# A change to a kernel

A Trainium2 kernel in raw Bass. Each change is traced through the code before it is run; then its result is given, and at the end why.

## The inputs

From the reference program:

~~~python
kernel_name = 'mk_seq_postln_d1_jaxref_r4_63a783'
_drawn_inputs = setup_inputs
def setup_inputs(seed: int=0):
    np.random.seed(seed)
    _w = jnp.asarray
    def _L0_attn_setup():
        import jax, jax.numpy as jnp
        import numpy as np
        import math
        D_MODEL = 256
        NHEAD = 16
        FACTOR = 5
        key = jax.random.key(seed)
        ks = jax.random.split(key, 9)
        d = D_MODEL
        s = 1.0 / math.sqrt(d)
        x = jax.random.normal(ks[0], (2, 512, d), dtype=jnp.float32)
        Wq = jax.random.normal(ks[1], (d, d), dtype=jnp.float32) * s
        bq = jnp.zeros((d,), dtype=jnp.float32)
        Wk = jax.random.normal(ks[2], (d, d), dtype=jnp.float32) * s
        bk = jnp.zeros((d,), dtype=jnp.float32)
        Wv = jax.random.normal(ks[3], (d, d), dtype=jnp.float32) * s
        bv = jnp.zeros((d,), dtype=jnp.float32)
        Wo = jax.random.normal(ks[4], (d, d), dtype=jnp.float32) * s
        bo = jnp.zeros((d,), dtype=jnp.float32)
        return {'x': x, 'Wq': Wq, 'bq': bq, 'Wk': Wk, 'bk': bk, 'Wv': Wv, 'bv': bv, 'Wo': Wo, 'bo': bo}
    _L0_attn_in = _L0_attn_setup()
    def _L0_ffn_setup():
        import jax, jax.numpy as jnp
        import numpy as np
        DIM = 256
        HIDDEN = 768
        SCALE = 1.0 / 127.0
        def _dequant(w_int, dtype):
            return w_int.astype(dtype) * jnp.asarray(SCALE, dtype)
        key = jax.random.key(seed)
        k_x, k_g, k_u, k_d = jax.random.split(key, 4)
        x = jax.random.normal(k_x, (4, 512, DIM), dtype=jnp.float32)
        w_gate = jax.random.randint(k_g, (HIDDEN, DIM), -127, 128, dtype=jnp.int32)
        w_up = jax.random.randint(k_u, (HIDDEN, DIM), -127, 128, dtype=jnp.int32)
        w_down = jax.random.randint(k_d, (DIM, HIDDEN), -127, 128, dtype=jnp.int32)
        return {'x': x, 'w_gate': w_gate, 'w_up': w_up, 'w_down': w_down}
    _L0_ffn_in = _L0_ffn_setup()
    _d = {'L0_attn_x': _L0_attn_in['x'], 'L0_attn_Wq': _L0_attn_in['Wq'], 'L0_attn_bq': _L0_attn_in['bq'], 'L0_attn_Wk': _L0_attn_in['Wk'], 'L0_attn_bk': _L0_attn_in['bk'], 'L0_attn_Wv': _L0_attn_in['Wv'], 'L0_attn_bv': _L0_attn_in['bv'], 'L0_attn_Wo': _L0_attn_in['Wo'], 'L0_attn_bo': _L0_attn_in['bo'], 'L0_ffn_w_gate': _L0_ffn_in['w_gate'], 'L0_ffn_w_up': _L0_ffn_in['w_up'], 'L0_ffn_w_down': _L0_ffn_in['w_down']}
    _x0 = _d['L0_attn_x']
    _d['L0_attn_x'] = jax.random.normal(jax.random.fold_in(jax.random.key(seed), 1), (16, 512, 256), dtype=_x0.dtype)
    del _x0
    return _d
def setup_inputs(seed=0):
    import zlib
    import numpy as np
    out = dict(_drawn_inputs(seed))
    spreads = {'L0_attn_bq': (0.0, 0.1),
     'L0_attn_bk': (0.0, 0.1),
     'L0_attn_bv': (0.0, 0.1),
     'L0_attn_bo': (0.0, 0.1)}
    factors = {}
    for name, (base, spread) in spreads.items():
        noise = np.random.default_rng([zlib.crc32(name.encode()), seed]).standard_normal(out[name].shape)
        drawn = base * np.exp(spread * noise) if base else spread * noise
        out[name] = jnp.asarray(drawn.astype(out[name].dtype))
    for name, factor in factors.items():
        out[name] = (out[name] * factor).astype(out[name].dtype)
    return out
~~~

## The kernel

This version passes the check below. Parts that the changes do not touch are left out, as marked.

~~~python
from contextlib import ExitStack
import numpy as np
import concourse.bass as bass
from concourse import mybir
B, L, DM = 16, 512, 256
H, D = 16, 16
HID = 768
TOP = 31
P = 128
C = DM // P
NT = L // P
HG = P // 32
NG = H // HG
NF = HID // P
# ... lines 15 to 17 left out
HALF = P // D
# ... lines 19 to 29 left out
BLOCKS = 4
BW = L // BLOCKS
RANKS = 16
TINY = 1.0e-30
COUNT0 = 1
AIMED = 2
COUNT1 = 3
BELOW = 4
# ... lines 38 to 63 stand in the diff
BF16 = mybir.dt.bfloat16
ALU = mybir.AluOpType
ACT = mybir.ActivationFunctionType
AX = mybir.AxisListType
def due(lag, n, first, rest):
# ... lines 69 to 87 stand in the diff
            uses.append(("down", DOWN_SLOTS[n]))
    return uses
def score_place(j):
# ... lines 91 to 95 left out
def counts(first, rest, upto=(TILES, None)):
    have = [0, 0]
    for n in range(TILES):
        for use in uses_of(n, first, rest):
# ... lines 100 to 106 left out
def place(b, n, what, part, first, rest):
    k = BANKS[n, (what, part)]
    have = counts(first, rest, (n, (what, part)))[k]
    if first:
        return k, PROLOGUE_COUNT[k] + have
    return k, (b - 1) * BATCH_COUNT[k] + (PROLOGUE_COUNT[k] + FIRST_COUNT[k] + have)
def tile_place(part):
    return part % 2, part // 2
def build(nc, xT, x, wqT, wkT, wvT, woT, bq, bk, bv, bo, wgT, wuT, wdT, ident_in, blocks_in, heads_in, ranks_in, out):
    with ExitStack() as ctx:
# ... lines 117 to 129 left out
        ranks = sb("ranks", [P, RANKS])
# ... lines 131 to 151 left out
        gram = sb("gram", [P, P], F32R)
        quad = sb("quad", [P, L], F32R)
        nmean = sb("nmean", [P, NT * HALF])
        msq = sb("msq", [P, NT * HALF])
        var = sb("var", [P, NT * HALF])
        varc = sb("varc", [P, NT * HALF])
        sd0 = sb("sd0", [P, NT * HALF])
        sd1 = sb("sd1", [P, NT * HALF])
        sd2 = sb("sd2", [P, NT * HALF])
        rsd = sb("rsd", [P, NT * HALF])
# ... lines 162 to 177 left out
        x1T = [sb(f"x1T{i}", [P, C, L], F32R) for i in range(2)]
        th = sb("th", [P, L])
# ... lines 180 to 189 left out
        s1 = sb("s1", [P, RING])
        cand = sb("cand", [P, CANDS, BLOCKS, 8])
        left = sb("left", [P, 2, BLOCKS * 8])
        best = sb("best", [P, 2, PAIR, RANKS])
        other = sb("other", [P, PAIR, RANKS])
        picked = sb("picked", [P, PAIR, RANKS])
        hidden = sb("hidden", [P, PAIR])
# ... lines 197 to 206 left out
        bench = [ps(f"bench{i}", [P, L]) for i in range(2)]
# ... lines 208 to 210 left out
        x_loaded = sem("x_loaded")
# ... lines 212 to 215 left out
        ready = [sem(f"ready{i}") for i in range(2)]
        taken = [sem(f"taken{i}") for i in range(2)]
# ... lines 218 to 222 left out
        sd_done = sem("sd_done")
# ... lines 224 to 230 left out
        dve_step = sem("dve_step")
# ... lines 232 to 248 left out
        x1_done = sem("x1_done")
        x1T_copied = sem("x1T_copied")
        x1T_split = sem("x1T_split")
        th_done = sem("th_done")
        h_done = sem("h_done")
        out_done = sem("out_done")
# ... lines 255 to 262 left out
        def _(sp):
# ... lines 264 to 269 left out
            def stack(h):
                r, at = h % HALF, h % 2 * 4 * D
                src = slice(r * D, (r + 1) * D)
                for i, (q, k) in enumerate(((hi[0], hi[1]), (hi[0], lo[1]), (lo[0], hi[1]), (lo[0], lo[1]))):
                    to = slice(at + i * D, at + (i + 1) * D)
                    sp.dma_start(QS[to, h // 2, :].bitcast(F32), q[src, :].bitcast(F32)).then_inc(stacked[h], 16)
                    sp.dma_start(KS[to, h // 2, :].bitcast(F32), k[src, :].bitcast(F32)).then_inc(stacked[h], 16)
            load_xT(0)
            sp.dma_start(ranks[:, :], ranks_in).then_inc(w_loaded, 16)
# ... lines 279 to 287 left out
            def steps(b, first, last):
                if not first:
                    wait_apart(sp, stored, b * 16)
                    load_x(b - 1)
                wait_apart(sp, lo_done, b * 4 + 4)
                for h in range(HALF, H):
# ... lines 294 to 300 stand in the diff
                    wait_apart(sp, lo_done, b * 4 + 6)
                    for h in range(HALF):
                        wait_apart(sp, st_done, b * TILES + NT * (h + 1))
                        stack(h)
                if not first:
                    wait_apart(sp, out_done, b * NT)
# ... lines 307 to 311 left out
            wait_apart(sp, stored, B * 16)
            load_x(B - 1)
            sp.wait_ge(out_done, B * NT)
            store(B - 1)
            sp.wait_ge(stored, 16 * (B + 1))
            sp.wait_ge(xT_loaded, 16 * (B + 1))
        @block.scalar
        def _(act):
# ... lines 320 to 346 left out
            def copy_values(g2, at):
                k, use = at
                act.wait_ge(ready[k], use + 1)
                both = bench[k][:, :].rearrange("p (n g h d) -> p n g h d", n=NT, g=2, h=HG)
                for g in range(2):
                    cp = nc.scalar.activation(V[:, :, 2 * g2 + g, 0:HG * VW].rearrange("p n (h v) -> p n h v", h=HG)[:, :, :, 0:D],
                                              both[:, :, g, :, :], ACT.Copy)
                    cp.then_inc(v_copied if g == 0 else taken[k], 1)
            def copy_flags(b, n, first, at):
# ... lines 356 to 360 left out
                nc.scalar.activation(flag_i[0:1, g % 2, 0:PAIR + 1], bench[k][0:1, 0:PAIR + 1], ACT.Copy).then_inc(taken[k], 1)
# ... lines 362 to 371 left out
            def count_second(T, n, first):
# ... lines 373 to 376 left out
                nc.scalar.activation(above[:, j % 4, :], S[:, score_place(j)[0], :], ACT.Sign, bias=nt1[:, j % 8:j % 8 + 1],
                                     accum_out=s1[:, j % RING:j % RING + 1]).then_inc(cnt1_done, 1)
            def exponentials(T, n, first):
                j = (n - EXPO) % TILES
                act.wait_ge(st_done, T - EXPO + 1)
# ... lines 382 to 393 stand in the diff
                    at = {use: place(b, n - 1, *use, first, rest) for use in uses}
                    if n % 16 == GROUP % 16 and due(GROUP, n, first, rest):
                        act.wait_ge(pv_done, T - PV)
                        nc.scalar.activation(ctxr[:, :], ctxT_ps[:, :], ACT.Copy).then_inc(raw_copied, 1)
                    if due(EXPO, n, first, rest):
                        exponentials(T, n, first)
                    for what, part in uses:
                        k, use = at[what, part]
                        if what in ("q", "k"):
                            split_high("qk".index(what), 1 if n < 32 else 0, (k, use), b + 1)
# ... lines 404 to 410 stand in the diff
                            act.wait_ge(ready[k], use + 1)
                            if part:
                                act.wait_ge(h_done, (b - 1) * NF + part)
                            nc.scalar.activation(th[:, :], bench[k][:, :], ACT.Tanh, scale=0.5 * DEQ).then_inc(th_done, 1)
                        if what == "up":
                            act.wait_ge(ready[k], use + 1)
                            nc.scalar.activation(ups[:, :], bench[k][:, :], ACT.Copy, scale=0.5 * DEQ * DEQ).then_inc(taken[k], 1)
                        if what in ("ctx_t", "x1_t"):
                            act.wait_ge(ready[k], use + 1)
                            dst, done = (ctxT, taken[k]) if what == "ctx_t" else (x1T[0], x1T_copied)
                            nc.scalar.activation(dst[:, :, part * 2 * P:(part + 1) * 2 * P]
                                                 .rearrange("p c (n t) -> p n c t", n=2),
                                                 bench[k][:, :].rearrange("p (n c t) -> p n c t", n=2, c=C),
                                                 ACT.Copy).then_inc(done, 1)
                    if due(COUNT0, n, first, rest):
# ... lines 426 to 447 stand in the diff
                for c in range(C):
                    mm = nc.tensor.matmul(bench[k][:, :], wqk[what][:, c, hb * P:(hb + 1) * P], xTs[:, c, :],
                                          start=(c == 0), stop=(c == C - 1))
                return mm
            def keys(k):
# ... lines 453 to 469 left out
            def project_values(g2, k):
                w = 2 * HG * D
                for t in range(NT):
                    o = bench[k][:, t * w:(t + 1) * w]
                    for c in range(C):
                        mm = nc.tensor.matmul(o, xTs[:, c, t * P:(t + 1) * P], wv[:, c, g2 * w:(g2 + 1) * w],
                                              start=(c == 0), stop=(c == C - 1))
                return mm
# ... lines 478 to 488 left out
            def below(T, n, first):
                j = (n - BELOW) % TILES
                (r, rows), q = stacks(j // NT), j % NT * P
                Y = Y_ps[j % 2]
                pe.wait_ge(cnt1_done, T - BELOW + 1)
                if not (first and n < BELOW + 2):
                    pe.wait_ge(blocks_done, T - BELOW - 1)
                nc.tensor.matmul(Y[:, :], nbig[:, :], ones_b[:, :], start=True, stop=False)
                nc.tensor.matmul(Y[:, :], nbig[:, :], above[:, j % 4, :], start=False, stop=False)
                nc.tensor.matmul(Y[:, :], QS[rows, r, q:q + P], KS[rows, r, :], start=False, stop=True,
                                 tile_position=(rows.start, 0)).then_inc(below_done, 1)
# ... lines 500 to 513 left out
            def values(T, n, b, first):
# ... lines 515 to 517 left out
                if j % 16 == 1 and not (first and n == PV + 1):
                    pe.wait_ge(raw_copied, b * NG + (n - PV) // 16)
                pe.wait_ge(exp_done, T - PV + 1)
# ... lines 521 to 527 left out
            def turn_context(G, k):
                pe.wait_ge(raw_copied, G)
                for n in range(NT):
# ... lines 531 to 537 stand in the diff
                for a in range(2):
                    for c in range(C):
                        tr = nc.tensor.transpose(bench[k][:, (a * C + c) * P:(a * C + c + 1) * P], src(a, c), ident[:, :])
# ... lines 541 to 549 left out
            def widen(w, f, k):
                for c in range(C):
                    for part in range(2):
                        mm = nc.tensor.matmul(bench[k][:, :], w[:, c, f * P:(f + 1) * P], x1T[part][:, c, :],
                                              start=(c + part == 0), stop=(c + part == C))
                return mm
            def narrow(t, k):
                for f in range(NF):
                    mm = nc.tensor.matmul(bench[k][:, 0:DM], hT[:, f, t * P:(t + 1) * P], wd[:, f, :],
# ... lines 559 to 565 stand in the diff
                for what, part in uses_of(n, first, rest):
                    k, use = place(b, n, what, part, first, rest)
                    pe.wait_ge(taken[k], use)
                    if what == "turn":
                        mm = turn_context(b * NG + n // 16 - 1, k)
# ... lines 571 to 577 stand in the diff
                        mm = project("qk".index(what), 1 if n < 32 else 0, k)
                    if what == "keys":
                        pe.wait_ge(hi_done, b * 4 + (4 if n < 32 else 6))
                        mm = keys(k)
# ... lines 582 to 587 left out
                    if what == "sums":
                        taken_up("quad", b, n, first)
                        mm = row_sums(k)
                    if what == "ctx_t":
                        pe.wait_ge(ctx_taken, b * NG)
# ... lines 593 to 599 stand in the diff
                        pe.wait_ge(x1_done, b * NT)
                        mm = turn_rows(lambda a, c: xs[:, 2 * part + a, c * P:(c + 1) * P], k)
# ... lines 602 to 608 stand in the diff
                        mm = widen(wu, part, k)
                    if what == "down":
                        pe.wait_ge(h_done, b * NF)
                        mm = narrow(part, k)
                    mm.then_inc(ready[k], 1)
# ... lines 614 to 623 stand in the diff
                        values(T, n, b, first)
                    on_bench(b, n, first, rest)
            pe.wait_ge(consts_done, 1)
# ... lines 627 to 629 left out
            for i, what in enumerate(PROLOGUE):
                k, use = tile_place(i)
                if use:
                    pe.wait_ge(taken[k], use)
# ... lines 634 to 638 left out
                if what == "gram":
                    pe.wait_ge(taken[0], 2)
                    mm = gram_matrix(k)
                if what == "quad":
                    pe.wait_ge(taken[1], 2)
                    mm = quadratic(k)
# ... lines 645 to 652 stand in the diff
            pe.wait_ge(taken[0], PROLOGUE_COUNT[0] + FIRST_COUNT[0])
            for c in range(C):
                nc.tensor.matmul(bench[0][0:1, 0:DM], bvc[:, c:c + 1], wo[:, c, :], start=(c == 0), stop=False)
            nc.tensor.matmul(bench[0][0:1, 0:DM], ones[:, 0:1], brow[:, :],
# ... lines 657 to 663 left out
        def _(dve):
            steps = [0]
            def mark(ins):
                ins.then_inc(dve_step, 1)
                steps[0] += 1
                return steps[0]
            def split_low(what, hb, splits, at):
                k, use = at
                dve.wait_ge(ready[k], use + 1)
# ... lines 673 to 675 left out
                nc.vector.scalar_tensor_tensor(out=lo[what][:, :], in0=bench[k][:, :], scalar=bqk[what][:, hb:hb + 1],
                                               in1=hi[what][:, :].bitcast(F32),
                                               op0=ALU.add, op1=ALU.subtract).then_inc(lo_done, 1)
                dve.wait_ge(lo_done, splits)
                dve.nop(nofuse=True).then_inc(taken[k], 1)
            def head_gram(at):
                k, use = at
                dve.wait_ge(ready[k], use + 1)
                nc.vector.tensor_tensor(gram[:, :], bench[k][:, 0:P], blk[:, :], ALU.mult).then_inc(taken[k], 1)
            def quadratic_terms(at):
                k, use = at
# ... lines 687 to 718 stand in the diff
                if not (first and n < ago):
                    dve.wait_ge(mask_done, T - ago + 1)
                nc.vector.tensor_scalar(S[:, at, :], S_ps[n % 2][:, :], 1.0, None, ALU.mult, op1=ALU.max,
                                        accum_out=rmax[:, n % RING:n % RING + 1]).then_inc(s_copied, 1)
            def aim(T, n):
# ... lines 724 to 726 left out
                nc.vector.tensor_scalar(nt1[:, j % 8:j % 8 + 1], s0[:, j % 8:j % 8 + 1], nb[:, hb, col:col + 1],
                                        na[:, hb, col:col + 1], ALU.mult, op1=ALU.add).then_inc(aimed_done, 1)
# ... lines 729 to 736 left out
            def sort_step(T, n, step):
# ... lines 738 to 744 left out
                if step == 1:
                    dve.wait_ge(dve_step, sorted_to[0])
                    sorted_to[0] = mark(nc.vector.match_replace(out=left[:, a, :], in_to_replace=b[:, 0:8], in_values=c,
                                                                imm_value=GONE))
# ... lines 749 to 769 stand in the diff
                                               op0=ALU.max, op1=ALU.is_gt,
                                               accum_out=flag[:, c, PAIR:PAIR + 1]).then_inc(flag_done, 1)
            def general(j):
                at, i = score_place(j)[0], j % RING
# ... lines 774 to 787 left out
            def check(n, at):
                k, use = at
                g = (n - CHECK) // PAIR
                c = g % 2
                wait_apart(dve, taken[k], use + 1)
                some = dve.value_load(flag_i[0:1, c, PAIR:PAIR + 1], min_val=0, max_val=PAIR * P)
                with dve.If(some > 0):
                    for t in range(PAIR):
                        flagged = dve.value_load(flag_i[0:1, c, t:t + 1], min_val=0, max_val=P)
                        with dve.If(flagged > 0):
                            general((g * PAIR + t) % TILES)
                dve.nop(nofuse=True).then_inc(thr_done, 1)
            def normalise(grp, G, at):
                k, use = at
                turned = bench[k][:, :].rearrange("p (h t v) -> p t h v", h=HG, t=NT)
                dve.wait_ge(ready[k], use + 1)
                nc.vector.reciprocal(rden[:, :, :], turned[:, :, :, D]).then_inc(rden_done, 1)
                dve.wait_ge(rden_done, G)
                nc.vector.tensor_tensor(ctxs[:, :, grp * HG:(grp + 1) * HG, :], turned[:, :, :, 0:D],
                                        rden[:, :, :].unsqueeze(3).to_broadcast([P, NT, HG, D]),
# ... lines 808 to 819 stand in the diff
                for t in tiles:
                    wait_apart(dve, stats_done, (b - 1) * 2 * NT + i * NT + t + 1)
                    nc.vector.bn_aggr(mv[:, t, :], stats[:, t, :]).then_inc(mv_done, 1)
            def slots(b, first, rest):
                dve.drain()
# ... lines 825 to 837 stand in the diff
                        if blocking:
                            top_of_block(T, n, i)
                    if due(AIMED, n, first, rest):
                        aim(T, n)
                    for what, part in uses:
                        k, use = at[what, part]
                        if what in ("q", "k"):
                            w = "qk".index(what)
                            split_low(w, 1 if n < 32 else 0, b * 4 + (2 if n < 32 else 4) + w + 1, (k, use))
                        if what == "gram":
# ... lines 848 to 879 stand in the diff
            nc.vector.memset(ones_b[:, :], 1.0)
            nc.vector.memset(onesc[:, :], 1.0)
# ... lines 882 to 885 left out
            nc.vector.tensor_scalar(nbig[:, :], ident[:, :], -BIG, None, ALU.mult).then_inc(consts_done, 1)
            split_low(0, 0, 1, tile_place(0))
            split_low(1, 0, 2, tile_place(1))
# ... lines 889 to 895 stand in the diff
            slots(B, False, True)
        @block.gpsimd
        def _(pool):
            def cut(b, T, n, first):
                j = (n - MASK) % TILES
                h, t, r = j // NT, j % NT, j % RING
                if j % PAIR == 0:
                    wait_apart(pool, thr_done, b * NP + (n - MASK) // PAIR + 1)
                if t == 0:
                    if not (first and n < MASK + MASKS * NT):
                        wait_apart(pool, st_done, T - MASK - (MASKS - 1) * NT)
                nc.gpsimd.tensor_scalar(mask[:, h % MASKS, t, :], S[:, score_place(j)[0], :], thr[:, r:r + 1], mb[:, r:r + 1], ALU.is_lt,
                                        op1=ALU.add).then_inc(mask_done, 1)
            def first_thresholds(G, hb):
                wait_apart(pool, sd_done, G + 1)
                n0 = G * 4
                nc.gpsimd.tensor_scalar(zsd[:, :], sd2[:, :], -Z / 2, None, ALU.mult).then_inc(stat_step, 1)
                nc.gpsimd.tensor_scalar(asd[:, :], sd2[:, :], -(Z2 + BETA * (L / 2 - EXPECTED)) / 2, None,
                                        ALU.mult).then_inc(stat_step, 1)
                nc.gpsimd.tensor_scalar(nb[:, hb, :], sd2[:, :], -BETA / 4, None, ALU.mult).then_inc(stat_step, 1)
                wait_apart(pool, stat_step, n0 + 2)
                nc.gpsimd.tensor_tensor(nt0[:, hb, :], zsd[:, :], nmean[:, :], ALU.add).then_inc(stat_step, 1)
                wait_apart(pool, stat_step, n0 + 4)
                nc.gpsimd.tensor_tensor(na[:, hb, :], nmean[:, :], asd[:, :], ALU.add).then_inc(stat_done, 1)
            def layer_norm(b, i):
                n = (b - 1) * 2 + i
                wait_apart(pool, mv_done, (n + 1) * NT)
                nc.gpsimd.tensor_scalar(veps[:, :], mv[:, :, 1], EPS, None, ALU.add).then_inc(ln_step, 1)
# ... lines 924 to 926 left out
                nc.gpsimd.tensor_tensor(mrstd[:, :], mv[:, :, 0], rstd[:, :], ALU.mult).then_inc(mrstd_done, 1)
                wait_apart(pool, mrstd_done, 2 * n + 1)
                nc.gpsimd.tensor_scalar(shift[:, :], mrstd[:, :], -1.0, None, ALU.mult).then_inc(mrstd_done, 1)
            def slots(b, first, rest):
                for n in range(TILES):
                    T = b * TILES + n
# ... lines 933 to 940 stand in the diff
                        if what == "up":
# ... lines 942 to 947 stand in the diff
            pool.wait_ge(pool_consts, 1)
            pool.nop(nofuse=True).then_inc(stored, 16)
            first_thresholds(0, 0)
            pool.wait_ge(ffn_loaded, 16 * 5)
            for i, w in enumerate((wg, wu)):
                nc.gpsimd.tensor_scalar(w[:, :, :].rearrange("p c n -> p (c n)"),
                                        hT[:, 3 * i:3 * i + 3, :].rearrange("p a n -> p (a n)").bitcast(I32), 1.0, None,
                                        ALU.mult).then_inc(deq_done, 1)
            nc.gpsimd.tensor_scalar(wd[:, :, :], wd[:, :, :].bitcast(I32), DEQ, None, ALU.mult).then_inc(deq_done, 1)
# ... lines 957 to 962 left out
def kernel(L0_attn_x, L0_attn_Wq, L0_attn_bq, L0_attn_Wk, L0_attn_bk, L0_attn_Wv, L0_attn_bv, L0_attn_Wo,
# ... lines 964 to 966 left out
    laid_out = {
# ... lines 968 to 975 left out
        "ranks": np.tile(2 * (TOP - np.arange(1, RANKS + 1, dtype=np.float32)) - L, (P, 1)),
# ... lines 977 to 979 left out
    for name in _INS:
        a = np.ascontiguousarray(laid_out[name])
        arrays[f"in_{name}"] = a
        args.append(nc.dram_tensor(f"in_{name}", a.shape, mybir.dt.from_np(a.dtype), kind="ExternalInput").ap())
# ... lines 984 to 987 left out
~~~

## The check

Each version is built for the chip and then run in the instruction-level simulator with its race detector on. The run must end, and the outputs must be finite and agree with the reference within bounds. A version can fail by a data race, a semaphore race, a deadlock, NaN or inf, wrong values, a read of memory that it has not written, or a refusal by the build. The simulator fills memory that was never written with NaN and refuses most reads of bytes that still belong to an earlier tile.

## Change 1, to the kernel above

~~~diff
--- before.py
+++ after.py
@@ -38,26 +38,31 @@
 BLOCK = 5
 SORT = 6
 PICK = 14
-CHECK = 15
-MASK = 15
-TURNED = 21
-EXPO = 22
-PV = 23
-GROUP = 39
+PICKED = 15
+THRESHOLD = 16
+CHECK = 17
+MASK = 17
+TURNED = 23
+EXPO = 24
+PV = 25
+GROUP = 41
 RING = 32
 S_PLACES = 22
 MASKS = 4
 CANDS = 16
 PAIR = 2 * NT
 NP = H // 2
-FLAGS, TURN = PICK % PAIR, GROUP % 16
-HALF_USES = {20: "q", 21: "k", 24: "keys", 25: "gram", 26: "quad", 28: "sums", 29: "v"}
-CTX_T, OUT_PROJ, X1_T = 27, (30, 31), 36
-FFN_SLOTS = {40: 0, 42: 1, 44: 2, 47: 3, 49: 4, 51: 5}
-DOWN_SLOTS = {54: 0, 55: 1, 57: 2, 58: 3}
-PROLOGUE = ("q", "k", "keys", "gram", "quad", "sums", "v")
-X1_AT, OUT_AT = OUT_PROJ[1] + 4, 62
-LN_SLOTS = {OUT_PROJ[1] + 2: 0, 60: 1}
+FLAGS, TURN = THRESHOLD % PAIR, GROUP % 16
+HALF_USES = {4: "v", 11: "q", 12: "k", 13: "keys", 14: "gram", 15: "quad", 17: "sums",
+             26: "v", 33: "q", 34: "k", 35: "keys", 36: "gram", 37: "quad", 56: "sums"}
+VALUES_AT = (4, 26)
+CTX_T, OUT_PROJ, X1_T = (27, 28), (30, 31), (38, 39)
+FFN_SLOTS = {43: 0, 45: 1, 47: 2, 50: 3, 52: 4, 54: 5}
+DOWN_SLOTS = {58: 0, 59: 1, 60: 2, 61: 3}
+PROLOGUE = ("q", "k", "keys", "gram", "quad", "sums")
+LN_SLOTS = {34: 0, 63: 1}
+X1_SLOTS = {36: (0, 1), 37: (2, 3)}
+OUT_SLOTS = {1: (0, 1), 2: (2, 3)}
 F32 = mybir.dt.float32
 F32R = mybir.dt.float32r
 I32 = mybir.dt.int32
@@ -69,19 +74,19 @@
     return (n >= lag and not rest) or (n < lag and not first)
 def uses_of(n, first, rest):
     uses = []
-    if n % PAIR == FLAGS and due(PICK, n, first, rest):
+    if n % PAIR == FLAGS and due(THRESHOLD, n, first, rest):
         uses.append(("flags", 0))
     if n % 16 == TURN and due(GROUP, n, first, rest):
         uses.append(("turn", 0))
-    if n % 32 in HALF_USES and not rest:
-        uses.append((HALF_USES[n % 32], 0))
+    if n in HALF_USES and not rest:
+        uses.append((HALF_USES[n], 0))
     if not first:
-        if n == CTX_T:
-            uses += [("ctx_t", 0), ("ctx_t", 1)]
+        if n in CTX_T:
+            uses.append(("ctx_t", CTX_T.index(n)))
         if n in OUT_PROJ:
             uses.append(("out_proj", OUT_PROJ.index(n)))
-        if n == X1_T:
-            uses += [("x1_t", 0), ("x1_t", 1)]
+        if n in X1_T:
+            uses.append(("x1_t", X1_T.index(n)))
         if n in FFN_SLOTS:
             uses += [("gate", FFN_SLOTS[n]), ("up", FFN_SLOTS[n])]
         if n in DOWN_SLOTS:
@@ -294,7 +299,7 @@
                     if not first:
                         wait_apart(sp, st_done, (b - 1) * TILES + NT * (h + 1))
                     stack(h)
-                k, use = place(b, 29, "v", 0, first, False)
+                k, use = place(b, VALUES_AT[1], "v", 0, first, False)
                 wait_apart(sp, ready[k], use + 1)
                 load_xT(b if last else b + 1)
                 if not last:
@@ -382,12 +387,12 @@
                 if not (first and n < EXPO + 4):
                     act.wait_ge(pv_done, T - EXPO - 3)
                 nc.scalar.activation(PT[:, j % 4, :], ST_ps[:, :], ACT.Exp, scale=SCALE).then_inc(exp_done, 1)
-            def normalised(b, i, done):
+            def normalised(b, i, tiles, done):
                 act.wait_ge(mrstd_done, (b - 1) * 4 + 2 * i + 2)
-                for t in range(NT):
+                for t in tiles:
                     nc.scalar.activation(xs[:, t, :], xs[:, t, :], ACT.Identity, bias=shift[:, t:t + 1],
                                          scale=rstd[:, t:t + 1]).then_inc(done, 1)
-            def slots(b, first, rest):
+            def slots(b, first, rest, finish):
                 for n in range(TILES):
                     T = b * TILES + n
                     uses = uses_of(n - 1, first, rest) if n else []
@@ -404,7 +409,7 @@
                         if what == "keys":
                             copy_keys((k, use))
                         if what == "v":
-                            copy_values(1 if n < 32 else 0, (k, use))
+                            copy_values(VALUES_AT.index(n - 1), (k, use))
                         if what == "flags":
                             copy_flags(b, n, first, (k, use))
                         if what == "gate":
@@ -426,22 +431,23 @@
                         count_first(T, n, b, first)
                     if due(COUNT1, n, first, rest):
                         count_second(T, n, first)
-                    if not first and n == X1_AT:
-                        normalised(b, 0, x1_done)
-                    if not first and n == OUT_AT:
-                        normalised(b, 1, out_done)
+                    if not first and n in X1_SLOTS:
+                        normalised(b, 0, X1_SLOTS[n], x1_done)
+                    if finish and n in OUT_SLOTS:
+                        normalised(b - 1, 1, OUT_SLOTS[n], out_done)
             act.wait_ge(consts_done, 1)
             act.wait_ge(w_loaded, 16 * N_W)
             split_high(0, 0, tile_place(0), None)
             split_high(1, 0, tile_place(1), None)
             copy_keys(tile_place(2))
-            copy_values(0, tile_place(6))
-            slots(0, True, False)
+            slots(0, True, False, False)
             act.wait_ge(brow_done, 1)
             nc.scalar.activation(brow[:, :], bench[0][0:1, 0:DM], ACT.Copy).then_inc(brow_copied, 1)
-            with act.Fori(1, B) as b:
-                slots(b, False, False)
-            slots(B, False, True)
+            slots(1, False, False, False)
+            with act.Fori(2, B) as b:
+                slots(b, False, False, True)
+            slots(B, False, True, True)
+            normalised(B, 1, range(NT), out_done)
         @block.tensor
         def _(pe):
             def project(what, hb, k):
@@ -531,7 +537,7 @@
                     tr = nc.tensor.transpose(bench[k][:, n * P:(n + 1) * P], ctxr[:, n * P:(n + 1) * P], ident[:, :])
                 return tr
             def sum_flags(b, n, k):
-                g = (n - PICK) // PAIR
+                g = (n - THRESHOLD) // PAIR
                 pe.wait_ge(flag_done, b * NP + g + 1)
                 return nc.tensor.matmul(bench[k][0:1, 0:PAIR + 1], onesc[:, :], flag[:, g % 2, :], start=True, stop=True)
             def turn_rows(src, k):
@@ -559,7 +565,7 @@
                                           start=(f == 0), stop=(f == NF - 1))
                 return mm
             def taken_up(what, b, n, first):
-                at = next(m for m in range(n, -1, -1) if HALF_USES.get(m % 32) == what)
+                at = next(m for m in range(n, -1, -1) if HALF_USES.get(m) == what)
                 k, use = place(b, at, what, 0, first, False)
                 pe.wait_ge(taken[k], use + 1)
             def on_bench(b, n, first, rest):
@@ -571,7 +577,7 @@
                     if what == "flags":
                         mm = sum_flags(b, n, k)
                     if what == "v":
-                        mm = project_values(1 if n < 32 else 0, k)
+                        mm = project_values(VALUES_AT.index(n), k)
                     if what in ("q", "k"):
                         if what == "q" and n > 32:
                             pe.wait_ge(xT_loaded, (b + 2) * 16)
@@ -593,7 +599,7 @@
                         mm = turn_rows(lambda a, c: ctxs[:, 2 * part + a, c * P // D:(c + 1) * P // D, :]
                                        .rearrange("p h d -> p (h d)"), k)
                     if what == "out_proj":
-                        kc, copied = place(b, CTX_T, "ctx_t", part, first, rest)
+                        kc, copied = place(b, CTX_T[part], "ctx_t", part, first, rest)
                         pe.wait_ge(taken[kc], copied + 1)
                         mm = project_out(part, k)
                     if what == "x1_t":
@@ -602,7 +608,7 @@
                     if what == "gate":
                         if part == 0:
                             for i in range(2):
-                                ks, split = place(b, X1_T, "x1_t", i, first, rest)
+                                ks, split = place(b, X1_T[i], "x1_t", i, first, rest)
                                 pe.wait_ge(taken[ks], split + 1)
                         mm = widen(wg, part, k)
                     if what == "up":
@@ -614,10 +620,10 @@
             def slots(b, first, rest):
                 for n in range(TILES):
                     T = b * TILES + n
+                    if due(BELOW, n, first, rest):
+                        below(T, n, first)
                     if not rest:
                         scores(T, n, b, first)
-                    if due(BELOW, n, first, rest):
-                        below(T, n, first)
                     if due(TURNED, n, first, rest):
                         turned(T, n, first)
                     if (n - PV) % 2 and due(PV, n, first, rest):
@@ -645,8 +651,6 @@
                 if what == "sums":
                     pe.wait_ge(taken[0], 3)
                     mm = row_sums(k)
-                if what == "v":
-                    mm = project_values(0, k)
                 mm.then_inc(ready[k], 1)
             slots(0, True, False)
             pe.wait_ge(ffn_loaded, 16 * 5)
@@ -687,32 +691,35 @@
                 dve.wait_ge(ready[k], use + 1)
                 nc.vector.tensor_tensor(quad[:, :], bench[k][:, :], hi[0][:, :].bitcast(F32),
                                         ALU.mult).then_inc(taken[k], 1)
-            def moments(at):
-                k, use = at
+            def moments(part, at):
                 n = NT * HALF
-                dve.wait_ge(ready[k], use + 1)
-                at = mark(nc.vector.tensor_scalar(nmean[:, :], bench[k][:, n:2 * n], -1.0 / L, None, ALU.mult))
-                dve.wait_ge(dve_step, at)
-                at = mark(nc.vector.scalar_tensor_tensor(out=msq[:, :], in0=bench[k][:, n:2 * n], scalar=1.0 / L,
-                                                         in1=nmean[:, :], op0=ALU.mult, op1=ALU.mult))
-                dve.wait_ge(dve_step, at)
-                nc.vector.scalar_tensor_tensor(out=var[:, :], in0=bench[k][:, 0:n], scalar=1.0 / L, in1=msq[:, :],
-                                               op0=ALU.mult, op1=ALU.add).then_inc(taken[k], 1)
-                dve.wait_ge(taken[k], use + 1)
-                dve.nop(nofuse=True)
-                at = mark(nc.vector.tensor_scalar(varc[:, :], var[:, :], TINY, None, ALU.max))
-                dve.wait_ge(dve_step, at)
-                at = mark(nc.vector.tensor_scalar(sd0[:, :].bitcast(I32), varc[:, :].bitcast(I32), 1, None,
-                                                  ALU.arith_shift_right))
-                dve.wait_ge(dve_step, at)
-                at = mark(nc.vector.tensor_scalar(sd1[:, :].bitcast(I32), sd0[:, :].bitcast(I32), float(0x1fbb67ae), None,
-                                                  ALU.add))
-                dve.wait_ge(dve_step, at)
-                at = mark(nc.vector.reciprocal(rsd[:, :], sd1[:, :]))
-                dve.wait_ge(dve_step, at)
-                at = mark(nc.vector.tensor_tensor(sd0[:, :], varc[:, :], rsd[:, :], ALU.mult))
-                dve.wait_ge(dve_step, at)
-                nc.vector.tensor_tensor(sd2[:, :], sd0[:, :], sd1[:, :], ALU.add).then_inc(sd_done, 1)
+                if part == 0:
+                    k, use = at
+                    dve.wait_ge(ready[k], use + 1)
+                    m = mark(nc.vector.tensor_scalar(nmean[:, :], bench[k][:, n:2 * n], -1.0 / L, None, ALU.mult))
+                    dve.wait_ge(dve_step, m)
+                    m = mark(nc.vector.scalar_tensor_tensor(out=msq[:, :], in0=bench[k][:, n:2 * n], scalar=1.0 / L,
+                                                            in1=nmean[:, :], op0=ALU.mult, op1=ALU.mult))
+                    dve.wait_ge(dve_step, m)
+                    nc.vector.scalar_tensor_tensor(out=var[:, :], in0=bench[k][:, 0:n], scalar=1.0 / L, in1=msq[:, :],
+                                                   op0=ALU.mult, op1=ALU.add).then_inc(taken[k], 1)
+                    dve.wait_ge(taken[k], use + 1)
+                    dve.nop(nofuse=True)
+                if part == 1:
+                    m = mark(nc.vector.tensor_scalar(varc[:, :], var[:, :], TINY, None, ALU.max))
+                    dve.wait_ge(dve_step, m)
+                    m = mark(nc.vector.tensor_scalar(sd0[:, :].bitcast(I32), varc[:, :].bitcast(I32), 1, None,
+                                                     ALU.arith_shift_right))
+                    dve.wait_ge(dve_step, m)
+                    m = mark(nc.vector.tensor_scalar(sd1[:, :].bitcast(I32), sd0[:, :].bitcast(I32), float(0x1fbb67ae), None,
+                                                     ALU.add))
+                    dve.wait_ge(dve_step, m)
+                if part == 2:
+                    m = mark(nc.vector.reciprocal(rsd[:, :], sd1[:, :]))
+                    dve.wait_ge(dve_step, m)
+                    m = mark(nc.vector.tensor_tensor(sd0[:, :], varc[:, :], rsd[:, :], ALU.mult))
+                    dve.wait_ge(dve_step, m)
+                    nc.vector.tensor_tensor(sd2[:, :], sd0[:, :], sd1[:, :], ALU.add).then_inc(sd_done, 1)
             def evacuate(T, n, first):
                 dve.wait_ge(scores_done, T + 1)
                 at, ago = score_place(n)
@@ -749,21 +756,30 @@
                 if step == 2:
                     dve.wait_ge(dve_step, sorted_to[0])
                     sorted_to[0] = mark(nc.vector.max(b[:, 8:16], left[:, a, :]))
+            picks = {}
             def pick(b, n):
                 g = (n - PICK) // PAIR
-                r, c, e = g * PAIR % RING, g % 2, g * PAIR % CANDS
+                r, e = g * PAIR % RING, g * PAIR % CANDS
                 dve.wait_ge(cnt1_done, b * TILES + (g + 1) * PAIR)
                 if sorted_to[0]:
                     dve.wait_ge(dve_step, sorted_to[0])
-                ne = mark(nc.vector.tensor_tensor(other[:, :, :], ranks[:, :].unsqueeze(1).to_broadcast([P, PAIR, RANKS]),
-                                                  s1[:, r:r + PAIR].unsqueeze(2).to_broadcast([P, PAIR, RANKS]),
-                                                  ALU.not_equal))
-                hid = mark(nc.vector.tensor_reduce(hidden[:, :], cand[:, e:e + PAIR, :, 7], AX.X, ALU.max))
-                dve.wait_ge(dve_step, ne)
-                pk = mark(nc.vector.scalar_tensor_tensor(out=picked[:, :, :], in0=other[:, :, :], scalar=-1.0e30,
-                                                         in1=best[:, c, :, :], op0=ALU.mult, op1=ALU.add))
+                picks["other"] = mark(nc.vector.tensor_tensor(
+                    other[:, :, :], ranks[:, :].unsqueeze(1).to_broadcast([P, PAIR, RANKS]),
+                    s1[:, r:r + PAIR].unsqueeze(2).to_broadcast([P, PAIR, RANKS]), ALU.not_equal))
+                picks["hidden"] = mark(nc.vector.tensor_reduce(hidden[:, :], cand[:, e:e + PAIR, :, 7], AX.X, ALU.max))
+            def pick_candidate(n):
+                g = (n - PICKED) // PAIR
+                r, c = g * PAIR % RING, g % 2
+                if "other" in picks:
+                    dve.wait_ge(dve_step, picks["other"])
+                picks["picked"] = mark(nc.vector.scalar_tensor_tensor(out=picked[:, :, :], in0=other[:, :, :], scalar=-1.0e30,
+                                                                      in1=best[:, c, :, :], op0=ALU.mult, op1=ALU.add))
                 mark(nc.vector.tensor_scalar(mb[:, r:r + PAIR], rmax[:, r:r + PAIR], 1.0 / BIG, None, ALU.mult))
-                dve.wait_ge(dve_step, pk)
+            def pick_threshold(n):
+                g = (n - THRESHOLD) // PAIR
+                r, c = g * PAIR % RING, g % 2
+                if "picked" in picks:
+                    dve.wait_ge(dve_step, picks["picked"])
                 t = mark(nc.vector.tensor_reduce(thr[:, r:r + PAIR], picked[:, :, :], AX.X, ALU.max))
                 dve.wait_ge(dve_step, t)
                 nc.vector.scalar_tensor_tensor(out=flag[:, c, 0:PAIR], in0=hidden[:, :], scalar=GONE, in1=thr[:, r:r + PAIR],
@@ -808,12 +824,14 @@
                                         ALU.mult).then_inc(ctx_taken, 1)
                 dve.wait_ge(ctx_taken, G)
                 dve.nop(nofuse=True).then_inc(taken[k], 1)
-            def residual(b, i, tiles, at):
+            def residual(tiles, at):
                 k, use = at
                 dve.wait_ge(ready[k], use + 1)
                 t0, t1 = tiles[0], tiles[-1] + 1
                 nc.vector.tensor_tensor(xs[:, t0:t1, :], bench[k][:, 0:(t1 - t0) * DM].rearrange("p (n d) -> p n d", n=t1 - t0),
                                         xs[:, t0:t1, :], ALU.add).then_inc(taken[k], 1)
+            def row_statistics(b, i, tiles, at):
+                k, use = at
                 dve.wait_ge(taken[k], use + 1)
                 for t in tiles:
                     nc.vector.bn_stats(stats[:, t, :], xs[:, t, :]).then_inc(stats_done, 1)
@@ -825,13 +843,18 @@
                 dve.sem_clear(dve_step)
                 steps[0] = 0
                 sorted_to[0] = 0
+                picks.clear()
                 for n in range(TILES):
                     T = b * TILES + n
                     uses = uses_of(n - 1, first, rest) if n else []
                     at = {use: place(b, n - 1, *use, first, rest) for use in uses}
                     sorting, blocking = due(SORT, n, first, rest), due(BLOCK, n, first, rest)
-                    if n % PAIR == FLAGS and due(PICK, n, first, rest):
+                    if n % PAIR == PICK % PAIR and due(PICK, n, first, rest):
                         pick(b, n)
+                    if n % PAIR == PICKED % PAIR and due(PICKED, n, first, rest):
+                        pick_candidate(n)
+                    if n % PAIR == THRESHOLD % PAIR and due(THRESHOLD, n, first, rest):
+                        pick_threshold(n)
                     for i in range(BLOCKS):
                         if sorting and i < 3:
                             sort_step(T, n, i)
@@ -848,32 +871,12 @@
                             head_gram((k, use))
                         if what == "quad":
                             quadratic_terms((k, use))
-                        if what == "sums":
-                            moments((k, use))
-                        if what == "turn":
-                            normalise((n - 1 - GROUP) // 16 % NG, b * NG + n // 16 - 1, (k, use))
-                        if what == "flags":
-                            check(n, (k, use))
-                    if not rest:
-                        evacuate(T, n, first)
-                    for what, part in uses:
-                        k, use = at[what, part]
-                        if what == "out_proj":
-                            if part == 0:
-                                dve.wait_ge(x_loaded, b * 16)
-                            residual(b, 0, (2 * part, 2 * part + 1), (k, use))
-                        if what == "x1_t":
-                            dve.wait_ge(x1T_copied, b * 2 - 1 + part)
-                            to = [x1T[j][:, :, part * 2 * P:(part + 1) * 2 * P].rearrange("p c (n t) -> p n c t", n=2)
-                                  for j in range(2)]
-                            nc.vector.tensor_tensor(to[1], bench[k][:, :].rearrange("p (n c t) -> p n c t", n=2, c=C),
-                                                    to[0].bitcast(F32), ALU.subtract).then_inc(taken[k], 1)
-                        if what == "gate":
-                            dve.wait_ge(th_done, (b - 1) * NF + part + 1)
-                            nc.vector.scalar_tensor_tensor(out=th[:, :], in0=th[:, :], scalar=1.0, in1=bench[k][:, :],
-                                                           op0=ALU.add, op1=ALU.mult).then_inc(taken[k], 1)
                         if what == "down":
-                            residual(b, 1, (part,), (k, use))
+                            residual((part,), (k, use))
+                            row_statistics(b, 1, (part,), (k, use))
+                    if not first and n - 2 in OUT_PROJ:
+                        part = OUT_PROJ.index(n - 2)
+                        row_statistics(b, 0, (2 * part, 2 * part + 1), place(b, n - 2, "out_proj", part, first, rest))
             nc.vector.memset(V[:, :, :, :], 0.0).then_inc(dve_step, 1)
             dve.wait_ge(dve_step, 1)
             nc.vector.memset(V[:, :, :, 0:HG * VW].rearrange("p n g (h v) -> p n g h v", h=HG)[:, :, :, :, D:VW], 1.0)
@@ -889,7 +892,8 @@
             head_gram(tile_place(3))
             quadratic_terms(tile_place(4))
             steps[0] = 2
-            moments(tile_place(5))
+            for part in range(3):
+                moments(part, tile_place(5))
             slots(0, True, False)
             with dve.Fori(1, B) as b:
                 slots(b, False, False)
@@ -933,8 +937,6 @@
                     if due(MASK, n, first, rest):
                         cut(b, T, n, first)
                     for what, part in uses_of(n - 1, first, rest) if n else []:
-                        if what == "sums":
-                            first_thresholds(b * 2 + (1 if n < 32 else 2), 1 if n < 32 else 0)
                         if what == "gate":
                             k, use = place(b, n - 1, "gate", part, first, rest)
                             pool.wait_ge(taken[k], use + 1)
@@ -942,6 +944,8 @@
                             k, use = place(b, n - 1, "up", part, first, rest)
                             pool.wait_ge(taken[k], use + 1)
                             nc.gpsimd.tensor_tensor(hT[:, part, :], th[:, :], ups[:, :], ALU.mult).then_inc(h_done, 1)
+                    if not rest and HALF_USES.get(n - 4) == "sums":
+                        first_thresholds(b * 2 + (1 if n < 32 else 2), 1 if n < 32 else 0)
                     if not first and n in LN_SLOTS:
                         layer_norm(b, LN_SLOTS[n])
             nc.gpsimd.memset(minus_half[:, :], -0.5).then_inc(pool_consts, 1)
~~~

### Trace

1. The hunks in order, without judgement.
- Constants: PICK is split into PICK 14, PICKED 15 and THRESHOLD 16. CHECK and MASK move to 17, TURNED to 23, EXPO to 24, PV to 25, GROUP to 41. `HALF_USES` is now keyed on the full `n`. `PROLOGUE` loses "v".
- `uses_of`: flags follow THRESHOLD, and ctx_t and x1_t take one part per slot.
- SP: the wait before `load_xT` uses `VALUES_AT[1]`.
- ACT: `normalised` takes tiles. The second norm moves to slots 1 and 2 of the next trip plus a tail call (`xs`, `out_done`).
- ACT: the prologue `copy_values` goes and trip 1 is peeled from the loop.
- PE: index changes in `sum_flags`, `taken_up`, `out_proj` and `gate`. `below` precedes `scores`. The prologue "v" goes.
- DVE: `moments` is cut into parts 0 to 2, `pick` into three functions, and `residual` into `residual` and `row_statistics`.
- DVE `slots`: calls of the three picks are added. The block of bench consumers is replaced. The prologue calls three parts of `moments`.
- Pool: `first_thresholds` moves to `n - 4` after "sums".

2. Prologue. PE places six items with `tile_place(i)`: q on (0,0), k on (1,0), keys (0,1), gram (1,1), quad (0,2), sums (1,2). ACT no longer calls `copy_values(0, tile_place(6))`, and PE no longer runs `project_values(0, k)`. Producer and consumer of "v" leave together. `for part in range(3): moments(part, tile_place(5))` increments `taken[1]` once, in part 0, and `sd_done` once, in part 2. Pool's `first_thresholds(0, 0)` waits for `sd_done` of 1, which is met.

3. The `moments` split. Does part 1 read `var` before it lands? Part 0 ends with `dve.wait_ge(taken[k], use + 1)` behind the instruction that writes `var`, so on the prologue path it is ordered. Within each part each `mark` is followed by a wait on its value. Part 2 reads `varc` and `sd1`, both waited for in part 1. The operands keep their engine and dtype. This closes for the prologue.

4. The pick split in trip 0. At n=14, 14 % 8 = 6 gives `pick`, g=0, which sets `picks["other"]`. At n=15 `pick_candidate` has g=0, r=0, c=0 and waits for that mark. At n=16 `pick_threshold` waits for `picks["picked"]`, reduces into `thr`, then writes `flag[:, 0, ...]` and increments `flag_done`. `sum_flags` at n=16 has g=(16-16)//8=0 and waits for `flag_done` of 1. The indices agree. The `picks.clear()` after `dve.drain()` keeps old marks from being used after `sem_clear`.

5. The DVE `slots` body, assembled. Old lines 825 to 837 are in one hunk, lines 838 to 847 are printed, and lines 848 to 879 are in the next hunk; no line in that range is hidden. The new loop over `uses` has four cases: q or k gives `split_low`; gram gives `head_gram`; quad gives `quadratic_terms`; down gives `residual` and `row_statistics`. After it stands only `if not first and n - 2 in OUT_PROJ:`. The hunk header says 12 lines after the change, and 7 context lines plus 5 added make 12, so nothing is missing from the reading.

6. What was removed there and does it return? The minus lines hold `moments((k, use))`, `normalise(...)`, `check(n, (k, use))`, `if not rest: evacuate(T, n, first)`, the `out_proj` `residual`, the x1_t split and the gate product. The plus lines of the whole diff contain no call of `normalise`, `check` or `evacuate`. The only call of `moments` is the prologue's, and `residual` is called only for "down". The definitions remain, without callers.

7. Consequence for scores. `evacuate` holds the printed `.then_inc(s_copied, 1)` and the writes of `S` and `rmax`. Nothing else printed writes `S`. Who reads it? ACT `count_second` at n=3 reads `S[:, score_place(j)[0], :]`, and Pool `cut` reads it at n=17. ACT's `count_first` runs from n=1. The waits at the head of `count_first` are left out, as are those of `scores`. The name `s_copied` suggests they wait for it, in which case ACT stops in slot 1 of trip 0, but that line is not shown.

8. Can a hang be settled on printed lines alone? Pool `cut` at n=17, trip 0: j=(17-17)%64=0, so `wait_apart(pool, thr_done, b * NP + (n - MASK) // PAIR + 1)` asks for `thr_done` of 1. The printed increment of `thr_done` is the last line of `check`, `dve.nop(nofuse=True).then_inc(thr_done, 1)`. `check` has no caller. Pool therefore never passes this slot, even if every other engine reached it.

9. A second path. "sums" is still a bench use at n=17 in `uses_of`, and PE issues `row_sums` there with an increment of `ready[k]`. Its `taken[k]` came from `moments` part 0, now uncalled in `slots`. The next use of that bank waits `pe.wait_ge(taken[k], use)` with one more count than arrives. The later "turn" and "gate" uses lack their DVE increments too; Pool's gate wait on `taken[k]` is likewise unmet. Also `sd_done` stays at 1, so `first_thresholds(b * 2 + 1, 1)` at n=21 waits for 2 for ever.

10. Remaining places. `first_thresholds` at n=21 and n=60 comes four slots after sums at 17 and 56, in line with a plan to run the `moments` parts in between; this fits the split functions and suggests calls lost in the edit. `row_statistics` after `out_proj` at n=32 and 33 waits for `taken[k]`, whose increment in the `out_proj` residual is gone too. ACT `normalised(b, 0, X1_SLOTS[n], x1_done)` waits for `mrstd_done`, which needs those statistics. The `below` and `scores` exchange on PE changes no operand.

11. Could another failure come before the stall? If `count_first` lacked a wait on `s_copied`, the read of never-written `S` would show first as an unwritten read. The Bass rules call for a wait on cross-engine data, and the Trainium skill's VectorE page says the DRAIN does not make a same-engine read-after-write safe. A wait there is therefore the likely form, and it stalls ACT at n=1. No wrong output can be reached, because trip 0 does not finish on Pool.

12. Forecast. The certain fault is the lost set of DVE consumers: `thr_done`, the loop's `sd_done` and several `taken` counts have waits but no increments. With `s_copied` also never raised, the engines most likely stop within the first few slots of trip 0. The alternative, a read of unwritten `S`, needs an unguarded reader and is less likely. A hang is expected.

Verdict before the run: it deadlocks (chance of passing: 1 in 100).

### Result

The version deadlocked.

~~~text
DeadlockException: Deadlock detected!
simulate(): machine quiescent with 20 timeline(s) still parked — deadlock:
  The program has branches, so an instruction said to be still to come may never run.
  Core 0: ACT is stuck at I-634 (Activation, kernel.py:375): s_copied
~~~

## Trying a fix

Step 6 found it, with steps 7 to 9. ACT stands at I-634 on s_copied, which only the uncalled evacuate raises. The repair must supply every DVE call that step lists, with moments parts 0, 1 and 2 in the three slots before Pool's first_thresholds.

~~~diff
--- before.py
+++ after.py
@@ -872,4 +872,31 @@
                         if what == "quad":
                             quadratic_terms((k, use))
+                        if what == "sums":
+                            moments(0, (k, use))
+                        if what == "turn":
+                            normalise((n - 1 - GROUP) // 16 % NG, b * NG + n // 16 - 1, (k, use))
+                        if what == "flags":
+                            check(n, (k, use))
+                    for part in (1, 2):
+                        if not rest and HALF_USES.get(n - 1 - part) == "sums":
+                            moments(part, None)
+                    if not rest:
+                        evacuate(T, n, first)
+                    for what, part in uses:
+                        k, use = at[what, part]
+                        if what == "out_proj":
+                            if part == 0:
+                                dve.wait_ge(x_loaded, b * 16)
+                            residual((2 * part, 2 * part + 1), (k, use))
+                        if what == "x1_t":
+                            dve.wait_ge(x1T_copied, b * 2 - 1 + part)
+                            to = [x1T[j][:, :, part * 2 * P:(part + 1) * 2 * P].rearrange("p c (n t) -> p n c t", n=2)
+                                  for j in range(2)]
+                            nc.vector.tensor_tensor(to[1], bench[k][:, :].rearrange("p (n c t) -> p n c t", n=2, c=C),
+                                                    to[0].bitcast(F32), ALU.subtract).then_inc(taken[k], 1)
+                        if what == "gate":
+                            dve.wait_ge(th_done, (b - 1) * NF + part + 1)
+                            nc.vector.scalar_tensor_tensor(out=th[:, :], in0=th[:, :], scalar=1.0, in1=bench[k][:, :],
+                                                           op0=ALU.add, op1=ALU.mult).then_inc(taken[k], 1)
                         if what == "down":
                             residual((part,), (k, use))
~~~

Each bench use gets its consumer back, and s_copied, thr_done and sd_done rise again. The sums at 17 and 56 give moments at 18 to 20 and 57 to 59, before Pool at 21 and 60; out_proj residuals at 31 and 32 precede their statistics. The order around evacuate is the old one. The risk is a hidden wait or ring distance that the moved slots break, since nothing past slot 1 has run yet. Chance of passing: 80 in 100.

The patched version passed the check.

The pass confirms that the restored DVE consumers were what the trip lacked, though not on a chip, where the patched version was not run. The patch cures the fault and gives up no part of the change; each call in its one hunk was not tested alone. Two phrases go too far. "only the uncalled evacuate raises" holds of printed lines. "nothing past slot 1 has run yet" is unsupported: the message gives no slot, and Pool's first printed wait on a lost increment is at 17.

## Why change 1 failed

The rule comes from the code: a wait needs an increment that some engine issues. Before the change each helper was called in DVE `slots`, so its increments came once per use or slot. A chip would hang too, since the engines synchronize only through semaphores, as the Trainium skill's architecture page states; the debugging page lists an unsatisfiable set of semaphore waits as a cause of hangs.

The trace in hindsight. Step 6 decided it by searching the plus lines for calls of `evacuate`, `check` and `normalise`; step 8 proved the hang on printed lines through `thr_done`. Steps 7 and 11 guessed the hidden waits on `s_copied`; the message confirms one on ACT, and the run stopped without meeting an unwritten read of `S` first. Which trip or slot ACT stopped in is not shown. The lost increments of steps 9 and 10 were not met one by one, but the patched version supplies all of them and passes, with `moments` in the gap that step 10 noticed.

To carry over. When a change rewrites the body of an engine's slot loop, list the calls and the inline instructions with increments on the minus lines, and account for each on the plus lines; a lost call or instruction takes its semaphore increments with it.
